# A change to a kernel

A Trainium2 kernel in Tile for eight cores. Each change is traced through the code before it is run; then its result is given, and at the end why.

## The inputs

From the reference program:

~~~python
kernel_name = 'mk_seq_preln_d1_jaxref_r8_98e748'
_drawn_inputs = setup_float32
def setup_float32(seed: int=0):
    np.random.seed(seed)
    _w = jnp.asarray
    def _L0_attn_setup():
        import jax, jax.numpy as jnp
        import numpy as np
        FEATS = 128
        HEAD = 16
        HEAD_DIM = FEATS // HEAD
        EPS = 1e-12
        def _l2norm(t):
            n = jnp.sqrt(jnp.sum(t * t, axis=-1, keepdims=True))
            return t / jnp.maximum(n, EPS)
        key = jax.random.key(0)
        ks = jax.random.split(key, 10)
        s = 0.02
        inp = {'x': jax.random.normal(ks[0], (4, 256, FEATS), dtype=jnp.float32), 'Wq': jax.random.normal(ks[1], (FEATS, FEATS), dtype=jnp.float32) * s, 'bq': jnp.zeros((FEATS,), dtype=jnp.float32), 'Wk': jax.random.normal(ks[2], (FEATS, FEATS), dtype=jnp.float32) * s, 'bk': jnp.zeros((FEATS,), dtype=jnp.float32), 'Wv': jax.random.normal(ks[3], (FEATS, FEATS), dtype=jnp.float32) * s, 'bv': jnp.zeros((FEATS,), dtype=jnp.float32), 'Wo': jax.random.normal(ks[4], (FEATS, FEATS), dtype=jnp.float32) * s, 'bo': jnp.zeros((FEATS,), dtype=jnp.float32), 'm': jnp.full((HEAD,), 0.5, dtype=jnp.float32)}
        return inp
    _L0_attn_in = _L0_attn_setup()
    def _L0_ffn_setup():
        import jax, jax.numpy as jnp
        import numpy as np
        B, S, H, E, K = (4, 256, 128, 8, 2)
        F = 4 * H
        key = jax.random.key(0)
        ks = jax.random.split(key, 6)
        s_h = 1.0 / np.sqrt(H)
        s_f = 1.0 / np.sqrt(F)
        return {'x': jax.random.normal(ks[0], (B, S, H), dtype=jnp.float32), 'Wg': jax.random.uniform(ks[1], (E, H), minval=-s_h, maxval=s_h, dtype=jnp.float32), 'w1': jax.random.uniform(ks[2], (E, H, F), minval=-s_h, maxval=s_h, dtype=jnp.float32), 'b1': jax.random.uniform(ks[3], (E, F), minval=-s_h, maxval=s_h, dtype=jnp.float32), 'w2': jax.random.uniform(ks[4], (E, F, H), minval=-s_f, maxval=s_f, dtype=jnp.float32), 'b2': jax.random.uniform(ks[5], (E, H), minval=-s_f, maxval=s_f, dtype=jnp.float32)}
    _L0_ffn_in = _L0_ffn_setup()
    _d = {'L0_attn_x': _L0_attn_in['x'], 'L0_attn_Wq': _L0_attn_in['Wq'], 'L0_attn_bq': _L0_attn_in['bq'], 'L0_attn_Wk': _L0_attn_in['Wk'], 'L0_attn_bk': _L0_attn_in['bk'], 'L0_attn_Wv': _L0_attn_in['Wv'], 'L0_attn_bv': _L0_attn_in['bv'], 'L0_attn_Wo': _L0_attn_in['Wo'], 'L0_attn_bo': _L0_attn_in['bo'], 'L0_attn_m': _L0_attn_in['m'], 'L0_ffn_Wg': _L0_ffn_in['Wg'], 'L0_ffn_w1': _L0_ffn_in['w1'], 'L0_ffn_b1': _L0_ffn_in['b1'], 'L0_ffn_w2': _L0_ffn_in['w2'], 'L0_ffn_b2': _L0_ffn_in['b2']}
    _x0 = _d['L0_attn_x']
    _d['L0_attn_x'] = jax.random.normal(jax.random.fold_in(jax.random.key(0), 1), (16, 256, 128), dtype=_x0.dtype)
    del _x0
    return _d
def setup_float32(seed=0):
    import zlib
    import numpy as np
    out = dict(_drawn_inputs(seed))
    spreads = {'L0_attn_bq': (0.0, 0.597),
     'L0_attn_bk': (0.0, 0.298),
     'L0_attn_bv': (0.0, 0.297),
     'L0_attn_bo': (0.0, 0.1),
     'L0_attn_m': (0.5, 0.6)}
    factors = {'L0_attn_Wk': 3.393, 'L0_attn_Wv': 3.557, 'L0_ffn_b1': 8.0, 'L0_ffn_b2': 6.768}
    for name, (base, spread) in spreads.items():
        noise = np.random.default_rng([zlib.crc32(name.encode()), seed]).standard_normal(out[name].shape)
        drawn = base * np.exp(spread * noise) if base else spread * noise
        out[name] = jnp.asarray(drawn.astype(out[name].dtype))
    for name, factor in factors.items():
        out[name] = (out[name] * factor).astype(out[name].dtype)
    return out
def setup_inputs():
    return {k: jnp.asarray(v).astype(jnp.bfloat16) for k, v in setup_float32(0).items()}
~~~

## The kernel

This version passes the check below.

~~~python
import concourse.bass as bass
import concourse.tile as tile
from concourse import mybir
from concourse.libnrt import PhysicalAddress, get_dma_mask_from_physical, logical_to_physical_core_id
F32 = mybir.dt.float32
BF = mybir.dt.bfloat16
ALU = mybir.AluOpType
ACTF = mybir.ActivationFunctionType
AX = mybir.AxisListType
ENG = mybir.EngineType
def input_shard_spec():
    return {"L0_attn_x": (("core_a", "core_b", "hbm"), None, None)}
def kernel(tc: tile.TileContext, ins: dict, outs: list) -> None:
    nc = tc.nc
    ins = {k: v[:] for k, v in ins.items()}
    out = outs[0][:]
    x = ins["L0_attn_x"]
    E, C = 8, 4
    ctx = []
    def pool(name, **kw):
        p = tc.tile_pool(name=name, **kw)
        ctx.append(p)
        return p.__enter__()
    cst = pool("cst", bufs=1)
    wk = pool("wk", bufs=2)
    gp = pool("gp", bufs=3)
    ps = pool("ps", bufs=2, space=bass.MemoryType.PSUM)
    every = cst.tile([128, 2, 8, 256], BF, name="every")
    ov = out.rearrange("(r b) (p j) f -> b p r (j f)", r=8, j=2)
    xt = cst.tile([128, 2, 2, 128], BF, name="xt")
    wkvq = cst.tile([128, 3, 128], BF, name="wkvq")
    bkvq = cst.tile([128, 3, 128], BF, name="bkvq")
    wo2 = cst.tile([128, 2, 128], BF, name="wo2")
    bo_bc = cst.tile([128, 128], BF, name="bo_bc")
    bo_col = cst.tile([128, 1], BF, name="bo_col")
    mcol = cst.tile([16, 1], BF, name="mcol")
    wg = cst.tile([8, 128], BF, name="wg")
    b2r = cst.tile([8, 128], BF, name="b2r")
    w1 = cst.tile([128, 8, 512], BF, name="w1")
    w1c = cst.tile([128, 8, 512], BF, name="w1c")
    w1p = cst.tile([128, 8, 512], BF, name="w1p")
    w2 = cst.tile([128, 8, 4, 128], BF, name="w2")
    w1v = ins["L0_ffn_w1"].rearrange("e h f -> h e f")
    w2v = ins["L0_ffn_w2"].rearrange("e (p c) h -> p e c h", c=4)
    xv = x.rearrange("b (p j) f -> p b j f", j=2)
    def bcast(name):
        return ins["L0_attn_" + name].unsqueeze(0).to_broadcast([128, 128])
    nc.sync.dma_start(out=xt[:, 0], in_=xv[:, 0])
    nc.sync.dma_start(out=wkvq[:, 0, :], in_=ins["L0_attn_Wk"])
    nc.sync.dma_start(out=wkvq[:, 1, :], in_=ins["L0_attn_Wv"])
    nc.sync.dma_start(out=bkvq[:, 0, :], in_=bcast("bk"))
    nc.sync.dma_start(out=bkvq[:, 1, :], in_=bcast("bv"))
    nc.sync.dma_start(out=xt[:, 1], in_=xv[:, 1])
    nc.sync.dma_start(out=wkvq[:, 2, :], in_=ins["L0_attn_Wq"])
    nc.sync.dma_start(out=bkvq[:, 2, :], in_=bcast("bq"))
    def load_w1(a, b):
        nc.sync.dma_start(out=w1[:, a:b, :], in_=w1v[:, a:b, :])
        nc.sync.dma_start(out=w1c[:, a:b, :], in_=w1v[127:128, a:b, :].to_broadcast([128, b - a, 512]))
    load_w1(0, 1)
    nc.sync.dma_start(out=wo2[:, 1, :], in_=ins["L0_attn_Wo"])
    load_w1(1, 2)
    nc.sync.dma_start(out=w1p[127:128, :, :], in_=ins["L0_ffn_b1"].unsqueeze(0))
    nc.sync.dma_start(out=w2[:, 0:2], in_=w2v[:, 0:2])
    load_w1(2, 4)
    nc.sync.dma_start(out=w2[:, 2:4], in_=w2v[:, 2:4])
    load_w1(4, 6)
    nc.sync.dma_start(out=w2[:, 4:6], in_=w2v[:, 4:6])
    load_w1(6, 8)
    nc.sync.dma_start(out=w2[:, 6:8], in_=w2v[:, 6:8])
    ones = cst.tile([128, 256], BF, name="ones")
    nc.vector.memset(ones[:], 1.0)
    ident = cst.tile([128, 128], BF, name="ident")
    nc.gpsimd.affine_select(out=ident[:], in_=ones[:, 0:128], pattern=[[1, 128]], compare_op=ALU.is_equal,
                            fill=0.0, base=0, channel_multiplier=-1)
    nc.gpsimd.dma_start(out=mcol[:], in_=ins["L0_attn_m"].unsqueeze(1))
    eh = cst.tile([16, 128], BF, name="eh")
    nc.gpsimd.affine_select(out=eh[:], in_=ones[0:16, 0:128], pattern=[[1, 128]], compare_op=ALU.is_ge,
                            fill=0.0, base=0, channel_multiplier=-8)
    nc.gpsimd.affine_select(out=eh[:], in_=eh[:], pattern=[[-1, 128]], compare_op=ALU.is_ge,
                            fill=0.0, base=7, channel_multiplier=8)
    nc.gpsimd.dma_start(out=bo_col[:], in_=ins["L0_attn_bo"].unsqueeze(1))
    nc.gpsimd.dma_start(out=bo_bc[:], in_=bcast("bo"))
    nc.gpsimd.dma_start(out=wg[:], in_=ins["L0_ffn_Wg"])
    nc.gpsimd.dma_start(out=b2r[:], in_=ins["L0_ffn_b2"])
    cen = cst.tile([128, 128], BF, name="cen")
    mean_m = cst.tile([128, 128], BF, name="mean_m")
    eps = cst.tile([128, 1], F32, name="eps")
    mhalf = cst.tile([128, 2], F32, name="mhalf")
    xT2 = [cst.tile([128, 256], BF, name=f"xT2{b}") for b in range(2)]
    smask = cst.tile([128, 128], F32, name="smask")
    wgt = cst.tile([128, 16], BF, name="wgt")
    th = cst.tile([16, 1], F32, name="th")
    sh = cst.tile([16, 1], F32, name="sh")
    esc = cst.tile([16, 128], BF, name="esc")
    wc = cst.tile([128, 3, 128], BF, name="wc")
    xbo = cst.tile([128, 2, 2, 128], F32, name="xbo")
    for b in range(2):
        nc.gpsimd.memset(xT2[b][:], 1.0)
    def misc(shape, dt, name):
        return ps.tile(shape, dt, name=name, tag="misc", bufs=2)
    def eo(shape, dt, name):
        return ps.tile(shape, dt, name=name, tag="eo", bufs=2)
    def prep(e):
        nc.gpsimd.tensor_tensor(w1p[0:127, e, :], w1[0:127, e, :], w1c[0:127, e, :], ALU.subtract)
    prep(0)
    prep(1)
    for b in range(2):
        nc.gpsimd.tensor_tensor(xbo[:, b], xt[:, b], bo_bc[:].unsqueeze(1).to_broadcast([128, 2, 128]), ALU.add)
    prep(2)
    prep(3)
    guard = tc.manual_schedule(engines={ENG.PE, ENG.Activation, ENG.DVE})
    guard.__enter__()
    nc.scalar.preload_act_table_set("natural_log_exp_and_others")
    nc.vector.memset(mean_m[:], 1.0 / 128)
    nc.vector.memset(eps[:], 1e-5)
    nc.vector.memset(mhalf[:], -0.5)
    nc.vector.tensor_scalar(cen[:], ident[:], -1.0 / 128, None, ALU.add)
    p_warm = eo([128, 256], F32, "p_warm")
    def fill(n, w=256):
        for _ in range(n):
            nc.tensor.matmul(p_warm[:, 0:w], ones[:, 0:128], ones[:, 0:w], start=True, stop=True)
    def head_scale_a():
        nc.scalar.activation(th[:], mcol[:], ACTF.Exp, scale=-1.0)
    def head_scale_b():
        nc.vector.tensor_scalar(th[:], th[:], 1.0, None, ALU.add)
        nc.vector.reciprocal(th[:], th[:])
    def head_scale_c():
        nc.scalar.activation(sh[:], th[:], ACTF.Exp, scale=-5.545177444479562)
    def head_scale_d():
        nc.vector.tensor_scalar(esc[:], eh[:], sh[:], None, ALU.mult)
        p_m = misc([128, 128], F32, "p_m")
        nc.tensor.matmul(p_m[:], esc[:], eh[:], start=True, stop=True)
        nc.vector.tensor_copy(smask[:], p_m[:])
    def wo_center():
        st = wk.tile([128, 6], F32, name="st_wo")
        mv = wk.tile([128, 2], F32, name="mv_wo")
        nc.vector.bn_stats(out=st[:], in_=wo2[:, 1, :])
        nc.vector.bn_aggr(out=mv[:], in_=st[:])
        nc.vector.tensor_scalar(wo2[:, 0, :], wo2[:, 1, :], mv[:, 0:1], None, ALU.subtract)
    def gate_w():
        wgc = wk.tile([8, 128], F32, name="wgc")
        wgh = wk.tile([8, 2, 128], BF, name="wgh")
        w127 = wk.tile([8, 1], F32, name="w127")
        p_wg = misc([128, 16], BF, "p_wg")
        nc.vector.tensor_copy(w127[:], wg[:, 127:128])
        nc.vector.tensor_scalar(wgc[:], wg[:], w127[:], None, ALU.subtract)
        nc.vector.tensor_copy(wgh[:, 0, :], wgc[:])
        nc.vector.tensor_tensor(wgh[:, 1, :], wgc[:], wgh[:, 0, :], ALU.subtract)
        for i in range(2):
            nc.tensor.transpose(p_wg[:, i * 8 : (i + 1) * 8], wgh[:, i, :], ident[:8, :8])
        nc.vector.tensor_copy(wgt[:], p_wg[:])
    S = [dict(), dict()]
    def stats(b):
        s = S[b]
        st = wk.tile([128, 2, 6], F32, name="st1")
        mv = wk.tile([128, 2, 2], F32, name="mv1")
        for j in range(2):
            nc.vector.bn_stats(out=st[:, j, :], in_=xt[:, b, j, :])
        for j in range(2):
            nc.vector.bn_aggr(out=mv[:, j, :], in_=st[:, j, :])
        s.update(mv=mv)
    def tp1(b):
        xT = wk.tile([128, 256], BF, name="xT")
        p_t = misc([128, 256], BF, "p_t")
        for j in range(2):
            nc.tensor.transpose(p_t[:, j * 128 : (j + 1) * 128], xt[:, b, j, :], ident[:])
        nc.scalar.copy(xT[:], p_t[:])
        S[b].update(xT=xT)
    def stds(b):
        s = S[b]
        lnv = wk.tile([128, 2], F32, name="lnv")
        std = wk.tile([128, 2], F32, name="std")
        rstd = wk.tile([128, 2], F32, name="rstd")
        nc.scalar.activation(lnv[:], s["mv"][:, :, 1], ACTF.Ln, bias=eps[:])
        nc.scalar.activation(std[:], lnv[:], ACTF.Exp, scale=0.5)
        nc.scalar.activation(rstd[:], lnv[:], ACTF.Exp, scale=-0.5)
        s.update(std=std, rstd=rstd)
    p_wc = [None]
    def wc_kv():
        p_wc[0] = eo([128, 3, 128], F32, "p_wc")
        for i in range(2):
            nc.tensor.matmul(p_wc[0][:, i, :], cen[:], wkvq[:, i, :], start=True, stop=True)
        nc.vector.tensor_copy(wc[:, 0:2, :], p_wc[0][:, 0:2, :])
    def wc_q():
        nc.tensor.matmul(p_wc[0][:, 2, :], cen[:], wkvq[:, 2, :], start=True, stop=True)
        nc.vector.tensor_copy(wc[:, 2, :], p_wc[0][:, 2, :])
    def main_mm(b, lo, hi):
        s = S[b]
        if "pk" not in s:
            s["pk"] = ps.tile([128, 2, 512], F32, name="pk", tag="h", bufs=2)
        for j in range(2):
            nc.tensor.matmul(s["pk"][:, j, lo * 128 : hi * 128], s["xT"][:, j * 128 : (j + 1) * 128], wc[:, lo:hi, :],
                             start=True, stop=False)
    def diag(b):
        s = S[b]
        dg = wk.tile([128, 2, 128], BF, name="dg")
        cl = wk.tile([128, 2], F32, name="cl")
        for j in range(2):
            nc.vector.tensor_scalar(dg[:, j, :], ident[:], s["std"][:, j : j + 1], None, ALU.mult)
        nc.vector.tensor_scalar(cl[:], s["rstd"][:], 1e12, None, ALU.mult)
        s.update(dg=dg, cl=cl)
    def bias_mm(b, lo, hi):
        s = S[b]
        for j in range(2):
            nc.tensor.matmul(s["pk"][:, j, lo * 128 : hi * 128], s["dg"][:, j, :], bkvq[:, lo:hi, :],
                             start=False, stop=True)
    def norm_sq(b, i, nm):
        s = S[b]
        sq = wk.tile([128, 2, 128], F32, name="sq" + nm)
        nc.scalar.activation(sq[:], s["pk"][:, :, i * 128 : (i + 1) * 128], ACTF.Square)
        s["sq" + nm] = sq
    def norm_red(b, nm):
        s = S[b]
        ss = wk.tile([128, 2, 16], F32, name="ss" + nm)
        nc.vector.tensor_reduce(ss[:], s["sq" + nm][:].rearrange("p t (h d) -> p t h d", d=8), AX.X, ALU.add)
        s["ss" + nm] = ss
    def norm_rs(b, nm):
        ss = S[b]["ss" + nm]
        nc.scalar.activation(ss[:], ss[:], ACTF.Ln)
        nc.scalar.activation(ss[:], ss[:], ACTF.Exp, scale=-0.5)
    def norm_mul(b, i, nm):
        s = S[b]
        o = wk.tile([128, 2, 128], BF, name=nm + "h")
        for j in range(2):
            nc.vector.scalar_tensor_tensor(
                o[:, j, :].rearrange("p (h d) -> p h d", d=8),
                s["ss" + nm][:, j, :].unsqueeze(2).to_broadcast([128, 16, 8]), s["cl"][:, j : j + 1],
                s["pk"][:, j, i * 128 : (i + 1) * 128].rearrange("p (h d) -> p h d", d=8), ALU.min, ALU.mult)
        s[nm + "h"] = o
    def vcopy(b, j):
        s = S[b]
        if j == 0:
            s["vv"] = wk.tile([128, 2, 128], BF, name="vv")
        nc.scalar.activation(s["vv"][:, j, :], s["pk"][:, j, 128:256], ACTF.Copy, scale=s["rstd"][:, j : j + 1])
    def q_tp(b):
        s = S[b]
        qT = wk.tile([128, 256], BF, name="qT")
        p_qt = misc([128, 256], BF, "p_qt")
        for j in range(2):
            nc.tensor.transpose(p_qt[:, j * 128 : (j + 1) * 128], s["qh"][:, j, :], ident[:])
        nc.vector.tensor_copy(qT[:], p_qt[:])
        s["qT"] = qT
    def vk(b):
        s = S[b]
        vkm = wk.tile([128, 128], BF, name="vkm")
        s["p_vm"] = eo([128, 3, 128], F32, "p_vm")
        for j in range(2):
            nc.tensor.matmul(s["p_vm"][:, 0, :], s["vv"][:, j, :], s["kh"][:, j, :], start=(j == 0), stop=(j == 1))
        nc.vector.tensor_tensor(vkm[:], s["p_vm"][:, 0, :], smask[:], ALU.mult)
        s["vkm"] = vkm
    def m_a():
        s = S[0]
        mb = wk.tile([128, 2, 128], BF, name="mb")
        nc.tensor.matmul(s["p_vm"][:, 1:3, :], s["vkm"][:], wo2[:], start=True, stop=True)
        nc.scalar.copy(mb[:, 0, :], s["p_vm"][:, 1, :])
        s["mb"] = mb
    def yt_pre():
        s = S[0]
        s["p_yt"] = misc([128, 2, 256], F32, "p_yt")
        nc.tensor.matmul(s["p_yt"][:, 0, :], cen[:], s["xT"][:], start=True, stop=False)
        nc.tensor.matmul(s["p_yt"][:, 0, :], cen[:], bo_col[:].to_broadcast([128, 256]), start=False, stop=False)
    def yt():
        s = S[0]
        sq = wk.tile([128, 256], BF, name="sqy")
        s["sqy"] = sq
        nc.tensor.matmul(s["p_yt"][:, 0, :], s["mb"][:, 0, :], s["qT"][:], start=False, stop=True)
        nc.scalar.activation(sq[:], s["p_yt"][:, 0, :], ACTF.Square)
        nc.vector.tensor_copy(s["mb"][:, 1, :], s["p_vm"][:, 2, :])
    def ln2_a():
        s = S[0]
        rt = wk.tile([128, 256], F32, name="rt")
        nc.tensor.matmul(s["p_yt"][:, 1, :], mean_m[:], s["sqy"][:], start=True, stop=True)
        nc.scalar.activation(rt[:], s["p_yt"][:, 1, :], ACTF.Ln, bias=eps[:])
        nc.scalar.activation(rt[:], rt[:], ACTF.Exp, scale=-0.5)
        nc.scalar.preload_act_table_set("gelu_and_others")
        nc.vector.tensor_tensor(xT2[0][0:127, :], s["p_yt"][0:127, 0, :], rt[0:127, :], ALU.mult)
    def m_b():
        s = S[1]
        mb = wk.tile([128, 2, 128], BF, name="mb")
        nc.tensor.matmul(s["p_vm"][:, 2, :], s["vkm"][:], wo2[:, 1, :], start=True, stop=True)
        nc.vector.tensor_copy(mb[:, 1, :], s["p_vm"][:, 2, :])
        s["mb"] = mb
    def y_mm(b, p, stop):
        s = S[b]
        for j in range(2):
            nc.tensor.matmul(p[:, j, :], s["qT"][:, j * 128 : (j + 1) * 128], s["mb"][:, 1, :], start=True, stop=stop)
    def ln2_b():
        s = S[1]
        st = wk.tile([128, 2, 6], F32, name="st2")
        mv = wk.tile([128, 2, 2], F32, name="mv2")
        rs = wk.tile([128, 2], F32, name="rs2")
        x1s = wk.tile([128, 2, 128], F32, name="x1s")
        p_y = misc([128, 2, 128], F32, "p_y")
        y_mm(1, p_y, True)
        nc.vector.tensor_tensor(x1s[:], p_y[:], xbo[:, 1], ALU.add)
        for j in range(2):
            nc.vector.bn_stats(out=st[:, j, :], in_=x1s[:, j, :])
        for j in range(2):
            nc.vector.bn_aggr(out=mv[:, j, :], in_=st[:, j, :])
        nc.vector.tensor_scalar(rs[:], mv[:, :, 1], 1e-5, None, ALU.add)
        nc.gpsimd.tensor_tensor(rs[:], rs[:], mhalf[:], ALU.pow)
        s.update(x1s=x1s, mv=mv, rs=rs)
    def ln2_b2():
        s = S[1]
        x1s, mv, rs = s["x1s"], s["mv"], s["rs"]
        xh = wk.tile([128, 2, 128], BF, name="xh2")
        for j in range(2):
            nc.vector.tensor_scalar(xh[:, j, :], x1s[:, j, :], mv[:, j, 0:1], rs[:, j : j + 1], ALU.subtract, ALU.mult)
        s["xh"] = xh
    def ln2_b3():
        p_t2 = misc([128, 256], BF, "p_t2")
        for j in range(2):
            nc.tensor.transpose(p_t2[:, j * 128 : (j + 1) * 128], S[1]["xh"][:, j, :], ident[:])
        nc.vector.tensor_copy(xT2[1][0:127, :], p_t2[0:127, :])
    def gate_a(b):
        s = S[b]
        p_g = misc([128, 2, 8], F32, "p_g")
        for j in range(2):
            for i in range(2):
                nc.tensor.matmul(p_g[:, j, :], xT2[b][:, j * 128 : (j + 1) * 128], wgt[:, i * 8 : (i + 1) * 8],
                                 start=(i == 0), stop=(i == 1))
        mx = wk.tile([128, 2, 8], F32, name="mx")
        msk = wk.tile([128, 2, 8], F32, name="msk")
        d = wk.tile([128, 2, 8], F32, name="d")
        t = wk.tile([128, 2, 8], F32, name="t")
        for j in range(2):
            nc.vector.max(out=mx[:, j, :], in_=p_g[:, j, :])
        nc.vector.tensor_tensor(d[:], p_g[:], mx[:, :, 0:1].to_broadcast([128, 2, 8]), ALU.subtract)
        nc.vector.tensor_tensor(msk[:], p_g[:], mx[:, :, 1:2].to_broadcast([128, 2, 8]), ALU.is_ge)
        nc.scalar.activation(t[:], d[:], ACTF.Tanh, scale=0.5)
        s.update(msk=msk, t=t, d=d)
    def gate_b(b):
        s = S[b]
        msk, t, d = s["msk"], s["t"], s["d"]
        sm = wk.tile([128, 2], F32, name="sm")
        gate = wk.tile([128, 2, 8], F32, name="gate")
        gbf = wk.tile([128, 2, 8], BF, name="gbf")
        gT = wk.tile([8, 256], BF, name="gT")
        nc.vector.tensor_scalar(d[:], t[:], -1.0, 1.0, ALU.mult, ALU.add)
        nc.vector.reciprocal(d[:], d[:])
        nc.vector.scalar_tensor_tensor(d[:], t[:], 1.0, d[:], ALU.add, ALU.mult)
        nc.vector.tensor_reduce(sm[:], d[:], AX.X, ALU.add)
        nc.vector.reciprocal(sm[:], sm[:])
        nc.vector.tensor_tensor(d[:], d[:], msk[:], ALU.mult)
        nc.vector.tensor_tensor(gate[:], d[:], sm[:].unsqueeze(2).to_broadcast([128, 2, 8]), ALU.mult)
        nc.vector.tensor_copy(gbf[:], gate[:])
        s.update(gate=gate, gbf=gbf, gT=gT)
    def gate_c(b):
        s = S[b]
        p_gt = misc([8, 256], BF, "p_gt")
        for j in range(2):
            nc.tensor.transpose(p_gt[:, j * 128 : (j + 1) * 128], s["gbf"][:, j, :], ident[:])
        nc.vector.tensor_copy(s["gT"][:], p_gt[:])
        p_b2 = misc([128, 2, 128], F32, "p_b2")
        if b == 0:
            s["x1s"] = wk.tile([128, 2, 128], F32, name="x1s")
        for j in range(2):
            if b == 0:
                nc.tensor.matmul(p_b2[:, j, :], s["qT"][:, j * 128 : (j + 1) * 128], s["mb"][:, 1, :],
                                 start=True, stop=False)
            nc.tensor.matmul(p_b2[:, j, :], s["gT"][:, j * 128 : (j + 1) * 128], b2r[:], start=(b == 1), stop=True)
        nc.vector.tensor_tensor(s["x1s"][:], p_b2[:], xbo[:, 0] if b == 0 else s["x1s"][:], ALU.add)
    w1x = w1p[:].rearrange("h e (p c) -> h e c p", c=4)
    def up(b, e):
        p_h = ps.tile([128, 4, 256], F32, name="p_h", tag="h", bufs=2)
        for c in range(C):
            nc.tensor.matmul(p_h[:, c, :], w1x[:, e, c, :], xT2[b][:], start=True, stop=True)
        g = gp.tile([128, 4, 256], BF, name="g")
        nc.scalar.activation(g[:], p_h[:], ACTF.Gelu)
        return g
    def down(b, e, g):
        s = S[b]
        p_e = ps.tile([128, 2, 128], F32, name="p_e", tag="eo", bufs=2)
        for j in range(2):
            for c in range(C):
                nc.tensor.matmul(p_e[:, j, :], g[:, c, j * 128 : (j + 1) * 128], w2[:, e, c, :],
                                 start=(c == 0), stop=(c == C - 1))
        for j in range(2):
            dst = s["mine"] if e == E - 1 else s["x1s"]
            nc.vector.scalar_tensor_tensor(dst[:, j, :], p_e[:, j, :], s["gate"][:, j, e : e + 1], s["x1s"][:, j, :],
                                           ALU.mult, ALU.add)
    def send(b, cc, sem):
        mine = S[b]["mine"]
        for arm in tc.SwitchCoreId([ENG.Pool, ENG.SP], n=256):
            rank = arm.logical % 8
            base = arm.logical - rank
            if rank == 0:
                total = 0
                for r in range(1, 8):
                    src = logical_to_physical_core_id(base + r, arm.node_id_4, trn_type="TRN2")
                    total += bin(get_dma_mask_from_physical(src, arm.pa.phys)).count("1")
                nc.sync.dma_start(out=ov[b, :, 0, :], in_=mine[:].rearrange("p j f -> p (j f)"))
                cc.wait_entry_barrier(synchronizes=[every[:, b, 1:8, :]])
                cc.wait_inc(sem, total, acquire=[every[:, b, 1:8, :]])
                nc.sync.dma_start(out=ov[b, :, 1:8, :], in_=every[:, b, 1:8, :])
            else:
                dst = logical_to_physical_core_id(base, arm.node_id_4, trn_type="TRN2")
                pa = PhysicalAddress.from_phys(dst)
                cc.remote_dma(every[:, b, rank, :], mine[:].rearrange("p j f -> p (j f)"), remote_sem=sem,
                              pid=pa.pnc, routing_id=pa.rid,
                              dma_engine_mask=get_dma_mask_from_physical(arm.pa.phys, dst))
    for b in range(2):
        S[b]["mine"] = cst.tile([128, 2, 128], BF, name=f"mine{b}")
    with tc.collective(replica_groups=[list(range(8))], shared_outs=[every[:]], sems=2) as cc:
        fill(8)
        stats(0)
        tp1(0)
        stds(0)
        wc_kv()
        fill(2)
        main_mm(0, 0, 2)
        diag(0)
        bias_mm(0, 0, 2)
        norm_sq(0, 0, "k")
        tp1(1)
        stats(1)
        head_scale_a()
        norm_red(0, "k")
        head_scale_b()
        vcopy(0, 0)
        wc_q()
        norm_rs(0, "k")
        stds(1)
        main_mm(0, 2, 3)
        bias_mm(0, 2, 3)
        main_mm(1, 0, 3)
        diag(1)
        norm_mul(0, 0, "k")
        vcopy(0, 1)
        head_scale_c()
        norm_sq(0, 2, "q")
        bias_mm(1, 0, 3)
        yt_pre()
        head_scale_d()
        norm_sq(1, 0, "k")
        vk(0)
        norm_red(0, "q")
        wo_center()
        norm_rs(0, "q")
        norm_mul(0, 2, "q")
        m_a()
        q_tp(0)
        yt()
        norm_red(1, "k")
        norm_rs(1, "k")
        norm_sq(1, 2, "q")
        norm_red(1, "q")
        norm_rs(1, "q")
        ln2_a()
        norm_mul(1, 0, "k")
        vcopy(1, 0)
        vcopy(1, 1)
        gate_w()
        for e in range(4, 8):
            prep(e)
        g = up(0, 0)
        gate_a(0)
        vk(1)
        norm_mul(1, 2, "q")
        gate_b(0)
        q_tp(1)
        m_b()
        g1 = up(0, 1)
        gate_c(0)
        ln2_b()
        steps = [(b, e) for b in range(2) for e in range(E)]
        gs = [g, g1]
        for i, (b, e) in enumerate(steps):
            if i == 1:
                ln2_b2()
            if i == 2:
                ln2_b3()
            if i == 3:
                gate_a(1)
            if i == 4:
                gate_b(1)
            if i == 5:
                gate_c(1)
            if i + 1 >= len(gs) and i + 1 < len(steps):
                gs.append(up(*steps[i + 1]))
            down(b, e, gs[i])
            if e == E - 1:
                send(b, cc, cc.sems[b])
    guard.__exit__(None, None, None)
    for p in reversed(ctx):
        p.__exit__(None, None, None)
~~~

## The check

Each version is built for the chip and then run in the instruction-level simulator with its race detector on. The run must end, and the outputs must be finite and agree with the reference within bounds. A version can fail by a data race, a semaphore race, a deadlock, NaN or inf, wrong values, a read of memory that it has not written, or a refusal by the build. The simulator fills memory that was never written with NaN and refuses most reads of bytes that still belong to an earlier tile. Tile gives a tile its slot at its first write; tiles of one tag take their slots in the order in which the code first writes them, while other ready work may be reordered; a deadlock over slots is found when the kernel is built.

## Change 1, to the kernel above

~~~diff
--- before.py
+++ after.py
@@ -28,8 +28,8 @@
     every = cst.tile([128, 2, 8, 256], BF, name="every")
     ov = out.rearrange("(r b) (p j) f -> b p r (j f)", r=8, j=2)
     xt = cst.tile([128, 2, 2, 128], BF, name="xt")
-    wkvq = cst.tile([128, 3, 128], BF, name="wkvq")
-    bkvq = cst.tile([128, 3, 128], BF, name="bkvq")
+    wkqv = cst.tile([128, 3, 128], BF, name="wkqv")
+    bkqv = cst.tile([128, 3, 128], BF, name="bkqv")
     wo2 = cst.tile([128, 2, 128], BF, name="wo2")
     bo_bc = cst.tile([128, 128], BF, name="bo_bc")
     bo_col = cst.tile([128, 1], BF, name="bo_col")
@@ -46,18 +46,18 @@
     def bcast(name):
         return ins["L0_attn_" + name].unsqueeze(0).to_broadcast([128, 128])
     nc.sync.dma_start(out=xt[:, 0], in_=xv[:, 0])
-    nc.sync.dma_start(out=wkvq[:, 0, :], in_=ins["L0_attn_Wk"])
-    nc.sync.dma_start(out=wkvq[:, 1, :], in_=ins["L0_attn_Wv"])
-    nc.sync.dma_start(out=bkvq[:, 0, :], in_=bcast("bk"))
-    nc.sync.dma_start(out=bkvq[:, 1, :], in_=bcast("bv"))
+    nc.sync.dma_start(out=wkqv[:, 0, :], in_=ins["L0_attn_Wk"])
+    nc.sync.dma_start(out=wkqv[:, 1, :], in_=ins["L0_attn_Wq"])
+    nc.sync.dma_start(out=bkqv[:, 0, :], in_=bcast("bk"))
+    nc.sync.dma_start(out=bkqv[:, 1, :], in_=bcast("bq"))
     nc.sync.dma_start(out=xt[:, 1], in_=xv[:, 1])
-    nc.sync.dma_start(out=wkvq[:, 2, :], in_=ins["L0_attn_Wq"])
-    nc.sync.dma_start(out=bkvq[:, 2, :], in_=bcast("bq"))
+    nc.sync.dma_start(out=wkqv[:, 2, :], in_=ins["L0_attn_Wv"])
+    nc.sync.dma_start(out=bkqv[:, 2, :], in_=bcast("bv"))
+    nc.sync.dma_start(out=wo2[:, 1, :], in_=ins["L0_attn_Wo"])
     def load_w1(a, b):
         nc.sync.dma_start(out=w1[:, a:b, :], in_=w1v[:, a:b, :])
         nc.sync.dma_start(out=w1c[:, a:b, :], in_=w1v[127:128, a:b, :].to_broadcast([128, b - a, 512]))
     load_w1(0, 1)
-    nc.sync.dma_start(out=wo2[:, 1, :], in_=ins["L0_attn_Wo"])
     load_w1(1, 2)
     nc.sync.dma_start(out=w1p[127:128, :, :], in_=ins["L0_ffn_b1"].unsqueeze(0))
     nc.sync.dma_start(out=w2[:, 0:2], in_=w2v[:, 0:2])
@@ -67,20 +67,24 @@
     nc.sync.dma_start(out=w2[:, 4:6], in_=w2v[:, 4:6])
     load_w1(6, 8)
     nc.sync.dma_start(out=w2[:, 6:8], in_=w2v[:, 6:8])
+    guard = tc.manual_schedule(engines={ENG.PE, ENG.Activation, ENG.DVE, ENG.Pool})
+    guard.__enter__()
+    nc.scalar.preload_act_table_set("natural_log_exp_and_others")
     ones = cst.tile([128, 256], BF, name="ones")
-    nc.vector.memset(ones[:], 1.0)
+    nc.vector.memset(ones[:, 0:128], 1.0)
+    nc.vector.memset(ones[:, 128:256], 1.0)
     ident = cst.tile([128, 128], BF, name="ident")
     nc.gpsimd.affine_select(out=ident[:], in_=ones[:, 0:128], pattern=[[1, 128]], compare_op=ALU.is_equal,
                             fill=0.0, base=0, channel_multiplier=-1)
-    nc.gpsimd.dma_start(out=mcol[:], in_=ins["L0_attn_m"].unsqueeze(1))
     eh = cst.tile([16, 128], BF, name="eh")
     nc.gpsimd.affine_select(out=eh[:], in_=ones[0:16, 0:128], pattern=[[1, 128]], compare_op=ALU.is_ge,
                             fill=0.0, base=0, channel_multiplier=-8)
     nc.gpsimd.affine_select(out=eh[:], in_=eh[:], pattern=[[-1, 128]], compare_op=ALU.is_ge,
                             fill=0.0, base=7, channel_multiplier=8)
+    nc.gpsimd.dma_start(out=mcol[:], in_=ins["L0_attn_m"].unsqueeze(1))
     nc.gpsimd.dma_start(out=bo_col[:], in_=ins["L0_attn_bo"].unsqueeze(1))
+    nc.gpsimd.dma_start(out=wg[:], in_=ins["L0_ffn_Wg"])
     nc.gpsimd.dma_start(out=bo_bc[:], in_=bcast("bo"))
-    nc.gpsimd.dma_start(out=wg[:], in_=ins["L0_ffn_Wg"])
     nc.gpsimd.dma_start(out=b2r[:], in_=ins["L0_ffn_b2"])
     cen = cst.tile([128, 128], BF, name="cen")
     mean_m = cst.tile([128, 128], BF, name="mean_m")
@@ -94,8 +98,9 @@
     esc = cst.tile([16, 128], BF, name="esc")
     wc = cst.tile([128, 3, 128], BF, name="wc")
     xbo = cst.tile([128, 2, 2, 128], F32, name="xbo")
-    for b in range(2):
-        nc.gpsimd.memset(xT2[b][:], 1.0)
+    nc.gpsimd.memset(xT2[0][:], 1.0)
+    xbo_add = lambda b: nc.gpsimd.tensor_tensor(
+        xbo[:, b], xt[:, b], bo_bc[:].unsqueeze(1).to_broadcast([128, 2, 128]), ALU.add)
     def misc(shape, dt, name):
         return ps.tile(shape, dt, name=name, tag="misc", bufs=2)
     def eo(shape, dt, name):
@@ -103,14 +108,11 @@
     def prep(e):
         nc.gpsimd.tensor_tensor(w1p[0:127, e, :], w1[0:127, e, :], w1c[0:127, e, :], ALU.subtract)
     prep(0)
+    xbo_add(0)
     prep(1)
-    for b in range(2):
-        nc.gpsimd.tensor_tensor(xbo[:, b], xt[:, b], bo_bc[:].unsqueeze(1).to_broadcast([128, 2, 128]), ALU.add)
     prep(2)
+    xbo_add(1)
     prep(3)
-    guard = tc.manual_schedule(engines={ENG.PE, ENG.Activation, ENG.DVE})
-    guard.__enter__()
-    nc.scalar.preload_act_table_set("natural_log_exp_and_others")
     nc.vector.memset(mean_m[:], 1.0 / 128)
     nc.vector.memset(eps[:], 1e-5)
     nc.vector.memset(mhalf[:], -0.5)
@@ -128,27 +130,31 @@
         nc.scalar.activation(sh[:], th[:], ACTF.Exp, scale=-5.545177444479562)
     def head_scale_d():
         nc.vector.tensor_scalar(esc[:], eh[:], sh[:], None, ALU.mult)
-        p_m = misc([128, 128], F32, "p_m")
-        nc.tensor.matmul(p_m[:], esc[:], eh[:], start=True, stop=True)
-        nc.vector.tensor_copy(smask[:], p_m[:])
-    def wo_center():
-        st = wk.tile([128, 6], F32, name="st_wo")
-        mv = wk.tile([128, 2], F32, name="mv_wo")
-        nc.vector.bn_stats(out=st[:], in_=wo2[:, 1, :])
-        nc.vector.bn_aggr(out=mv[:], in_=st[:])
-        nc.vector.tensor_scalar(wo2[:, 0, :], wo2[:, 1, :], mv[:, 0:1], None, ALU.subtract)
-    def gate_w():
-        wgc = wk.tile([8, 128], F32, name="wgc")
-        wgh = wk.tile([8, 2, 128], BF, name="wgh")
-        w127 = wk.tile([8, 1], F32, name="w127")
-        p_wg = misc([128, 16], BF, "p_wg")
+        S[0]["p_m"] = eo([128, 128], F32, "p_m")
+        nc.tensor.matmul(S[0]["p_m"][:], esc[:], eh[:], start=True, stop=True)
+    def head_scale_e():
+        nc.vector.tensor_copy(smask[:], S[0]["p_m"][:])
+    st_wo = cst.tile([128, 6], F32, name="st_wo")
+    mv_wo = cst.tile([128, 2], F32, name="mv_wo")
+    def wo_a():
+        nc.vector.bn_stats(out=st_wo[:], in_=wo2[:, 1, :])
+        nc.vector.bn_aggr(out=mv_wo[:], in_=st_wo[:])
+    def wo_b():
+        nc.vector.tensor_scalar(wo2[:, 0, :], wo2[:, 1, :], mv_wo[:, 0:1], None, ALU.subtract)
+    wgc = cst.tile([8, 128], F32, name="wgc")
+    wgh = cst.tile([8, 2, 128], BF, name="wgh")
+    w127 = cst.tile([8, 1], F32, name="w127")
+    def gate_w_a():
         nc.vector.tensor_copy(w127[:], wg[:, 127:128])
         nc.vector.tensor_scalar(wgc[:], wg[:], w127[:], None, ALU.subtract)
         nc.vector.tensor_copy(wgh[:, 0, :], wgc[:])
         nc.vector.tensor_tensor(wgh[:, 1, :], wgc[:], wgh[:, 0, :], ALU.subtract)
+    def gate_w_b():
+        S[0]["p_wg"] = misc([128, 16], BF, "p_wg")
         for i in range(2):
-            nc.tensor.transpose(p_wg[:, i * 8 : (i + 1) * 8], wgh[:, i, :], ident[:8, :8])
-        nc.vector.tensor_copy(wgt[:], p_wg[:])
+            nc.tensor.transpose(S[0]["p_wg"][:, i * 8 : (i + 1) * 8], wgh[:, i, :], ident[:8, :8])
+    def gate_w_c():
+        nc.vector.tensor_copy(wgt[:], S[0]["p_wg"][:])
     S = [dict(), dict()]
     def stats(b):
         s = S[b]
@@ -160,29 +166,30 @@
             nc.vector.bn_aggr(out=mv[:, j, :], in_=st[:, j, :])
         s.update(mv=mv)
     def tp1(b):
-        xT = wk.tile([128, 256], BF, name="xT")
-        p_t = misc([128, 256], BF, "p_t")
-        for j in range(2):
-            nc.tensor.transpose(p_t[:, j * 128 : (j + 1) * 128], xt[:, b, j, :], ident[:])
-        nc.scalar.copy(xT[:], p_t[:])
-        S[b].update(xT=xT)
+        S[b]["xT"] = wk.tile([128, 256], BF, name="xT")
+        S[b]["p_t"] = misc([128, 256], BF, "p_t")
+        for j in range(2):
+            nc.tensor.transpose(S[b]["p_t"][:, j * 128 : (j + 1) * 128], xt[:, b, j, :], ident[:])
+    def tp1_copy(b):
+        nc.scalar.copy(S[b]["xT"][:], S[b]["p_t"][:])
     def stds(b):
         s = S[b]
-        lnv = wk.tile([128, 2], F32, name="lnv")
-        std = wk.tile([128, 2], F32, name="std")
-        rstd = wk.tile([128, 2], F32, name="rstd")
-        nc.scalar.activation(lnv[:], s["mv"][:, :, 1], ACTF.Ln, bias=eps[:])
-        nc.scalar.activation(std[:], lnv[:], ACTF.Exp, scale=0.5)
-        nc.scalar.activation(rstd[:], lnv[:], ACTF.Exp, scale=-0.5)
-        s.update(std=std, rstd=rstd)
+        s["lnv"] = wk.tile([128, 2], F32, name="lnv")
+        s["std"] = wk.tile([128, 2], F32, name="std")
+        nc.scalar.activation(s["lnv"][:], s["mv"][:, :, 1], ACTF.Ln, bias=eps[:])
+        nc.scalar.activation(s["std"][:], s["lnv"][:], ACTF.Exp, scale=0.5)
+    def rstds(b):
+        s = S[b]
+        s["rstd"] = wk.tile([128, 2], F32, name="rstd")
+        nc.scalar.activation(s["rstd"][:], s["lnv"][:], ACTF.Exp, scale=-0.5)
     p_wc = [None]
-    def wc_kv():
+    def wc_kq():
         p_wc[0] = eo([128, 3, 128], F32, "p_wc")
         for i in range(2):
-            nc.tensor.matmul(p_wc[0][:, i, :], cen[:], wkvq[:, i, :], start=True, stop=True)
+            nc.tensor.matmul(p_wc[0][:, i, :], cen[:], wkqv[:, i, :], start=True, stop=True)
         nc.vector.tensor_copy(wc[:, 0:2, :], p_wc[0][:, 0:2, :])
-    def wc_q():
-        nc.tensor.matmul(p_wc[0][:, 2, :], cen[:], wkvq[:, 2, :], start=True, stop=True)
+    def wc_v():
+        nc.tensor.matmul(p_wc[0][:, 2, :], cen[:], wkqv[:, 2, :], start=True, stop=True)
         nc.vector.tensor_copy(wc[:, 2, :], p_wc[0][:, 2, :])
     def main_mm(b, lo, hi):
         s = S[b]
@@ -193,61 +200,63 @@
                              start=True, stop=False)
     def diag(b):
         s = S[b]
-        dg = wk.tile([128, 2, 128], BF, name="dg")
-        cl = wk.tile([128, 2], F32, name="cl")
-        for j in range(2):
-            nc.vector.tensor_scalar(dg[:, j, :], ident[:], s["std"][:, j : j + 1], None, ALU.mult)
-        nc.vector.tensor_scalar(cl[:], s["rstd"][:], 1e12, None, ALU.mult)
-        s.update(dg=dg, cl=cl)
+        s["dg"] = wk.tile([128, 2, 128], BF, name="dg")
+        for j in range(2):
+            nc.vector.tensor_scalar(s["dg"][:, j, :], ident[:], s["std"][:, j : j + 1], None, ALU.mult)
+    def clamp(b):
+        s = S[b]
+        s["cl"] = wk.tile([128, 2], F32, name="cl")
+        nc.vector.tensor_scalar(s["cl"][:], s["rstd"][:], 1e12, None, ALU.mult)
     def bias_mm(b, lo, hi):
         s = S[b]
         for j in range(2):
-            nc.tensor.matmul(s["pk"][:, j, lo * 128 : hi * 128], s["dg"][:, j, :], bkvq[:, lo:hi, :],
+            nc.tensor.matmul(s["pk"][:, j, lo * 128 : hi * 128], s["dg"][:, j, :], bkqv[:, lo:hi, :],
                              start=False, stop=True)
-    def norm_sq(b, i, nm):
-        s = S[b]
-        sq = wk.tile([128, 2, 128], F32, name="sq" + nm)
-        nc.scalar.activation(sq[:], s["pk"][:, :, i * 128 : (i + 1) * 128], ACTF.Square)
-        s["sq" + nm] = sq
-    def norm_red(b, nm):
-        s = S[b]
-        ss = wk.tile([128, 2, 16], F32, name="ss" + nm)
-        nc.vector.tensor_reduce(ss[:], s["sq" + nm][:].rearrange("p t (h d) -> p t h d", d=8), AX.X, ALU.add)
-        s["ss" + nm] = ss
-    def norm_rs(b, nm):
-        ss = S[b]["ss" + nm]
+    def norm_sq(b):
+        s = S[b]
+        s["sq"] = wk.tile([128, 2, 256], F32, name="sq")
+        s["ss"] = wk.tile([128, 2, 32], F32, name="ss")
+        for j in range(2):
+            nc.scalar.activation(s["sq"][:, j, :], s["pk"][:, j, 0:256], ACTF.Square)
+    def norm_red(b):
+        s = S[b]
+        for j in range(2):
+            nc.vector.tensor_reduce(s["ss"][:, j, :], s["sq"][:, j, :].rearrange("p (h d) -> p h d", d=8), AX.X, ALU.add)
+    def norm_rs(b):
+        ss = S[b]["ss"]
         nc.scalar.activation(ss[:], ss[:], ACTF.Ln)
         nc.scalar.activation(ss[:], ss[:], ACTF.Exp, scale=-0.5)
-    def norm_mul(b, i, nm):
-        s = S[b]
-        o = wk.tile([128, 2, 128], BF, name=nm + "h")
-        for j in range(2):
-            nc.vector.scalar_tensor_tensor(
-                o[:, j, :].rearrange("p (h d) -> p h d", d=8),
-                s["ss" + nm][:, j, :].unsqueeze(2).to_broadcast([128, 16, 8]), s["cl"][:, j : j + 1],
-                s["pk"][:, j, i * 128 : (i + 1) * 128].rearrange("p (h d) -> p h d", d=8), ALU.min, ALU.mult)
-        s[nm + "h"] = o
+    def norm_mul(b, i, j):
+        s = S[b]
+        nm = "kh" if i == 0 else "qh"
+        if j == 0:
+            s[nm] = wk.tile([128, 2, 128], BF, name=nm)
+        nc.vector.scalar_tensor_tensor(
+            s[nm][:, j, :].rearrange("p (h d) -> p h d", d=8),
+            s["ss"][:, j, i * 16 : (i + 1) * 16].unsqueeze(2).to_broadcast([128, 16, 8]), s["cl"][:, j : j + 1],
+            s["pk"][:, j, i * 128 : (i + 1) * 128].rearrange("p (h d) -> p h d", d=8), ALU.min, ALU.mult)
     def vcopy(b, j):
         s = S[b]
         if j == 0:
             s["vv"] = wk.tile([128, 2, 128], BF, name="vv")
-        nc.scalar.activation(s["vv"][:, j, :], s["pk"][:, j, 128:256], ACTF.Copy, scale=s["rstd"][:, j : j + 1])
+        nc.scalar.activation(s["vv"][:, j, :], s["pk"][:, j, 256:384], ACTF.Copy, scale=s["rstd"][:, j : j + 1])
     def q_tp(b):
         s = S[b]
-        qT = wk.tile([128, 256], BF, name="qT")
-        p_qt = misc([128, 256], BF, "p_qt")
-        for j in range(2):
-            nc.tensor.transpose(p_qt[:, j * 128 : (j + 1) * 128], s["qh"][:, j, :], ident[:])
-        nc.vector.tensor_copy(qT[:], p_qt[:])
-        s["qT"] = qT
+        s["qT"] = wk.tile([128, 256], BF, name="qT")
+        s["p_qt"] = misc([128, 256], BF, "p_qt")
+        for j in range(2):
+            nc.tensor.transpose(s["p_qt"][:, j * 128 : (j + 1) * 128], s["qh"][:, j, :], ident[:])
+    def q_copy(b):
+        nc.vector.tensor_copy(S[b]["qT"][:], S[b]["p_qt"][:])
     def vk(b):
         s = S[b]
-        vkm = wk.tile([128, 128], BF, name="vkm")
         s["p_vm"] = eo([128, 3, 128], F32, "p_vm")
         for j in range(2):
             nc.tensor.matmul(s["p_vm"][:, 0, :], s["vv"][:, j, :], s["kh"][:, j, :], start=(j == 0), stop=(j == 1))
-        nc.vector.tensor_tensor(vkm[:], s["p_vm"][:, 0, :], smask[:], ALU.mult)
-        s["vkm"] = vkm
+    def vk_mask(b):
+        s = S[b]
+        s["vkm"] = wk.tile([128, 128], BF, name="vkm")
+        nc.vector.tensor_tensor(s["vkm"][:], s["p_vm"][:, 0, :], smask[:], ALU.mult)
     def m_a():
         s = S[0]
         mb = wk.tile([128, 2, 128], BF, name="mb")
@@ -265,14 +274,12 @@
         s["sqy"] = sq
         nc.tensor.matmul(s["p_yt"][:, 0, :], s["mb"][:, 0, :], s["qT"][:], start=False, stop=True)
         nc.scalar.activation(sq[:], s["p_yt"][:, 0, :], ACTF.Square)
-        nc.vector.tensor_copy(s["mb"][:, 1, :], s["p_vm"][:, 2, :])
     def ln2_a():
         s = S[0]
         rt = wk.tile([128, 256], F32, name="rt")
         nc.tensor.matmul(s["p_yt"][:, 1, :], mean_m[:], s["sqy"][:], start=True, stop=True)
         nc.scalar.activation(rt[:], s["p_yt"][:, 1, :], ACTF.Ln, bias=eps[:])
         nc.scalar.activation(rt[:], rt[:], ACTF.Exp, scale=-0.5)
-        nc.scalar.preload_act_table_set("gelu_and_others")
         nc.vector.tensor_tensor(xT2[0][0:127, :], s["p_yt"][0:127, 0, :], rt[0:127, :], ALU.mult)
     def m_b():
         s = S[1]
@@ -329,37 +336,47 @@
         nc.vector.tensor_tensor(msk[:], p_g[:], mx[:, :, 1:2].to_broadcast([128, 2, 8]), ALU.is_ge)
         nc.scalar.activation(t[:], d[:], ACTF.Tanh, scale=0.5)
         s.update(msk=msk, t=t, d=d)
-    def gate_b(b):
-        s = S[b]
-        msk, t, d = s["msk"], s["t"], s["d"]
-        sm = wk.tile([128, 2], F32, name="sm")
-        gate = wk.tile([128, 2, 8], F32, name="gate")
-        gbf = wk.tile([128, 2, 8], BF, name="gbf")
-        gT = wk.tile([8, 256], BF, name="gT")
+    def gate_b1(b):
+        s = S[b]
+        s["sm"] = wk.tile([128, 2], F32, name="sm")
+        s["gate"] = wk.tile([128, 2, 8], F32, name="gate")
+        s["gbf"] = wk.tile([128, 2, 8], BF, name="gbf")
+        s["gT"] = wk.tile([8, 256], BF, name="gT")
+        d, t = s["d"], s["t"]
         nc.vector.tensor_scalar(d[:], t[:], -1.0, 1.0, ALU.mult, ALU.add)
         nc.vector.reciprocal(d[:], d[:])
+    def gate_b2(b):
+        s = S[b]
+        d, t = s["d"], s["t"]
         nc.vector.scalar_tensor_tensor(d[:], t[:], 1.0, d[:], ALU.add, ALU.mult)
-        nc.vector.tensor_reduce(sm[:], d[:], AX.X, ALU.add)
-        nc.vector.reciprocal(sm[:], sm[:])
-        nc.vector.tensor_tensor(d[:], d[:], msk[:], ALU.mult)
-        nc.vector.tensor_tensor(gate[:], d[:], sm[:].unsqueeze(2).to_broadcast([128, 2, 8]), ALU.mult)
-        nc.vector.tensor_copy(gbf[:], gate[:])
-        s.update(gate=gate, gbf=gbf, gT=gT)
+        nc.vector.tensor_reduce(s["sm"][:], d[:], AX.X, ALU.add)
+    def gate_b3(b):
+        s = S[b]
+        d = s["d"]
+        nc.vector.reciprocal(s["sm"][:], s["sm"][:])
+        nc.vector.tensor_tensor(d[:], d[:], s["msk"][:], ALU.mult)
+        nc.vector.tensor_tensor(s["gate"][:], d[:], s["sm"][:].unsqueeze(2).to_broadcast([128, 2, 8]), ALU.mult)
+    def gate_b4(b):
+        s = S[b]
+        nc.vector.tensor_copy(s["gbf"][:], s["gate"][:])
+    def x1_a():
+        s = S[0]
+        s["x1s"] = wk.tile([128, 2, 128], F32, name="x1s")
+        p_y = misc([128, 2, 128], F32, "p_y")
+        y_mm(0, p_y, True)
+        nc.vector.tensor_tensor(s["x1s"][:], p_y[:], xbo[:, 0], ALU.add)
     def gate_c(b):
         s = S[b]
         p_gt = misc([8, 256], BF, "p_gt")
         for j in range(2):
             nc.tensor.transpose(p_gt[:, j * 128 : (j + 1) * 128], s["gbf"][:, j, :], ident[:])
         nc.vector.tensor_copy(s["gT"][:], p_gt[:])
+    def gate_d(b):
+        s = S[b]
         p_b2 = misc([128, 2, 128], F32, "p_b2")
-        if b == 0:
-            s["x1s"] = wk.tile([128, 2, 128], F32, name="x1s")
-        for j in range(2):
-            if b == 0:
-                nc.tensor.matmul(p_b2[:, j, :], s["qT"][:, j * 128 : (j + 1) * 128], s["mb"][:, 1, :],
-                                 start=True, stop=False)
-            nc.tensor.matmul(p_b2[:, j, :], s["gT"][:, j * 128 : (j + 1) * 128], b2r[:], start=(b == 1), stop=True)
-        nc.vector.tensor_tensor(s["x1s"][:], p_b2[:], xbo[:, 0] if b == 0 else s["x1s"][:], ALU.add)
+        for j in range(2):
+            nc.tensor.matmul(p_b2[:, j, :], s["gT"][:, j * 128 : (j + 1) * 128], b2r[:], start=True, stop=True)
+        nc.vector.tensor_tensor(s["x1s"][:], p_b2[:], s["x1s"][:], ALU.add)
     w1x = w1p[:].rearrange("h e (p c) -> h e c p", c=4)
     def up(b, e):
         p_h = ps.tile([128, 4, 256], F32, name="p_h", tag="h", bufs=2)
@@ -405,77 +422,113 @@
         fill(8)
         stats(0)
         tp1(0)
+        tp1_copy(0)
         stds(0)
-        wc_kv()
+        rstds(0)
+        wc_kq()
         fill(2)
         main_mm(0, 0, 2)
         diag(0)
+        clamp(0)
+        head_scale_a()
+        stats(1)
+        head_scale_b()
         bias_mm(0, 0, 2)
-        norm_sq(0, 0, "k")
         tp1(1)
-        stats(1)
-        head_scale_a()
-        norm_red(0, "k")
-        head_scale_b()
-        vcopy(0, 0)
-        wc_q()
-        norm_rs(0, "k")
-        stds(1)
+        wc_v()
+        tp1_copy(1)
         main_mm(0, 2, 3)
         bias_mm(0, 2, 3)
-        main_mm(1, 0, 3)
+        norm_sq(0)
+        head_scale_c()
+        stds(1)
+        norm_red(0)
+        vcopy(0, 0)
+        vcopy(0, 1)
+        norm_rs(0)
+        rstds(1)
+        head_scale_d()
+        wo_a()
         diag(1)
-        norm_mul(0, 0, "k")
-        vcopy(0, 1)
-        head_scale_c()
-        norm_sq(0, 2, "q")
-        bias_mm(1, 0, 3)
+        main_mm(1, 0, 2)
+        fill(2)
+        bias_mm(1, 0, 2)
+        main_mm(1, 2, 3)
+        bias_mm(1, 2, 3)
         yt_pre()
-        head_scale_d()
-        norm_sq(1, 0, "k")
+        head_scale_e()
+        wo_b()
+        norm_mul(0, 0, 0)
+        norm_mul(0, 0, 1)
+        norm_sq(1)
+        fill(2)
         vk(0)
-        norm_red(0, "q")
-        wo_center()
-        norm_rs(0, "q")
-        norm_mul(0, 2, "q")
+        norm_mul(0, 1, 0)
+        norm_mul(0, 1, 1)
+        vk_mask(0)
+        q_tp(0)
+        q_copy(0)
         m_a()
-        q_tp(0)
+        fill(2)
         yt()
-        norm_red(1, "k")
-        norm_rs(1, "k")
-        norm_sq(1, 2, "q")
-        norm_red(1, "q")
-        norm_rs(1, "q")
+        nc.vector.tensor_copy(S[0]["mb"][:, 1, :], S[0]["p_vm"][:, 2, :])
+        norm_red(1)
+        norm_rs(1)
+        gate_w_a()
+        fill(2)
         ln2_a()
-        norm_mul(1, 0, "k")
+        nc.scalar.preload_act_table_set("gelu_and_others")
+        gate_w_b()
+        fill(4)
         vcopy(1, 0)
         vcopy(1, 1)
-        gate_w()
+        clamp(1)
+        gate_w_c()
+        nc.gpsimd.memset(xT2[1][:], 1.0)
         for e in range(4, 8):
             prep(e)
+        gate_a(0)
         g = up(0, 0)
-        gate_a(0)
+        norm_mul(1, 0, 0)
+        norm_mul(1, 0, 1)
+        gate_b1(0)
         vk(1)
-        norm_mul(1, 2, "q")
-        gate_b(0)
+        norm_mul(1, 1, 0)
+        gate_b2(0)
+        norm_mul(1, 1, 1)
+        gate_b3(0)
+        g1 = up(0, 1)
+        x1_a()
+        vk_mask(1)
         q_tp(1)
+        q_copy(1)
         m_b()
-        g1 = up(0, 1)
-        gate_c(0)
-        ln2_b()
+        gate_b4(0)
         steps = [(b, e) for b in range(2) for e in range(E)]
         gs = [g, g1]
         for i, (b, e) in enumerate(steps):
             if i == 1:
+                gate_c(0)
+            if i == 2:
+                gate_d(0)
+            if i == 3:
+                ln2_b()
+            if i == 4:
                 ln2_b2()
-            if i == 2:
+            if i == 5:
                 ln2_b3()
-            if i == 3:
+            if i == 6:
                 gate_a(1)
-            if i == 4:
-                gate_b(1)
-            if i == 5:
+            if i == 7:
+                gate_b1(1)
+                gate_b2(1)
+            if i == 8:
+                gate_b3(1)
+                gate_b4(1)
+            if i == 9:
                 gate_c(1)
+            if i == 10:
+                gate_d(1)
             if i + 1 >= len(gs) and i + 1 < len(steps):
                 gs.append(up(*steps[i + 1]))
             down(b, e, gs[i])
~~~

### Trace

1. The diff, in order.
   - `wkvq`/`bkvq` become `wkqv`/`bkqv`: slot 1 is now q and slot 2 is v. The Wo load moves earlier on SP.
   - The guard opens before `ones` and adds Pool. `ones` is written in two halves. The Pool DMAs are reordered.
   - `xT2[1]`'s memset moves late. `xbo` adds interleave with `prep`.
   - `p_m` moves from tag `misc` to `eo`. `wo_*` and `gate_w_*` are split, with scratch in `cst`.
   - Copies are split from transposes, `rstds` from `stds`, and `clamp` from `diag`.
   - k and q norms merge: `sq` [128,2,256], `ss` [128,2,32].
   - `gate_b` is split in four. `x1_a` is new. `gate_d` now adds only the b2 term.
   - Call order changes, with new `fill` calls and later steps for batch 1.

2. Is the new k, q, v order consistent? `wkqv[:, 1, :]` takes Wq and `bkqv[:, 1, :]` takes bq; slot 2 takes Wv and bv. `wc[:, 0:2, :]` therefore holds k and q, and `wc[:, 2, :]` holds v. `norm_mul` with i=0 reads pk columns 0:128 with ss 0:16. With i=1 it reads 128:256 with ss 16:32 and writes `qh`. `vcopy` reads 256:384. The 256 squared columns reduce in eights to 32 sums. Every index agrees.

3. Do the accumulation groups in `pk` survive? Each j row is 512 fp32, one bank. For batch 0, `main_mm(0, 0, 2)` opens and `bias_mm(0, 0, 2)` closes with no start in those banks between. `main_mm(0, 2, 3)` then starts in the same bank. The Trainium skill's PSUM page states that such a start clears the bits of the whole bank but not its data. The k and q group is already complete, so its values stay readable, and `bias_mm(0, 2, 3)` follows directly. For batch 1, a `fill(2)` falls between the first pair, but it writes `p_warm` in another bank. No group is cut.

4. `p_yt[:, 0, :]` opens in `yt_pre` and closes in `yt`. Between them PE writes `p_warm`, `p_vm` and `p_qt`, all other tiles in other banks. `ln2_a` starts `p_yt[:, 1, :]` only after the closing matmul, so the sum stands.

5. Can `eo`, two slots, deadlock now that `p_warm` lives much longer? First writes run p_warm, p_wc, p_m, p_vm(0), p_vm(1), p_e.
   - p_m needs p_wc gone; its last reader is the copy in `wc_v`, earlier in the code.
   - p_vm(0) needs p_m gone; `head_scale_e()` stands before `vk(0)`.
   - The last fill is `fill(4)`, ahead of `vk(1)`, so p_vm(1) can have p_warm's slot. p_vm(0) is finished too after the `mb[:, 1, :]` copy.
   - p_e(0) takes the other slot; p_e(1) follows the p_vm(1) copy in `m_b()`.

   Every release precedes the claim in code order, so no cycle forms.

6. `misc`, two slots: p_t(0), p_t(1), p_yt, p_qt(0), p_wg, p_g(0), p_y, p_qt(1), then one at a time. p_yt takes p_t(0)'s slot after `tp1_copy(0)`. While p_yt is held until `ln2_a`, only p_qt(0) is claimed, in p_t(1)'s place. `p_wg` comes after `q_copy(0)`, and p_g(0) after `ln2_a`. p_y waits on `gate_w_c`, already issued, and p_qt(1) on `gate_a(0)`'s readers. The chain closes.

7. `h`, two slots of two banks: `up(0, 0)` needs pk(0); its last readers are `vcopy(0, 1)` and `norm_mul(0, 1, 1)`, both earlier. `up(0, 1)` stands after `norm_mul(1, 1, 1)`, pk(1)'s last reader. PSUM is 2 + 2 + 4 = 8 banks, exactly the eight present.

8. Does Pool in program order block something? Its compute, DMAs and sends come in this order: two selects into `eh` after `ident`, small DMAs, memset, prep 0 to 3 with the two `xbo` adds, memset `xT2[1]`, prep 4 to 7, the pow in `ln2_b` at i=3, and the sends at i=7 and i=15. The preps wait on SP loads alone, which depend on no compute. The pow waits on DVE work issued before it. No Pool compute follows that a blocked send could starve. The second select reads the first one's `eh`, a dependency Tile tracks. How the builder treats `SwitchCoreId` with Pool under the guard is not printed.

9. Is anything read before it is written? `ones[:, 0:w]` with w=256 is covered by both memsets. `ident` reads only the first half. `rstd(0)` precedes `clamp(0)`; `clamp(1)` precedes `norm_mul(1, 0, 0)`. `wo_b` precedes `m_a`, which reads both halves of `wo2`. `wgt` comes from `gate_w_c`, ahead of `gate_a(0)`. Row 127 of `xT2[1]` comes from the late memset, which precedes `ln2_b3` at i=5 and `up(1, 0)`, issued at i=7. `S` is bound before any helper that uses it runs. All have writers.

10. Does splitting the b2 term change the sum?
    - Batch 0: `x1_a` writes x1s = y + xbo, using `mb[:, 1, :]` copied after `yt()`. Steps 0 and 1 accumulate, and `gate_d(0)` adds b2 at i=2, after `gate_c(0)` at i=1.
    - Middle trip: `ln2_b` creates x1s(1) at i=3 and `ln2_b2` reads it at i=4, before any `down(1, ·)`.
    - `gate_b3(1)` runs at i=8 ahead of `down(1, 0)`, so `gate` exists. `gate_d(1)` at i=10 adds b2 before `down(1, 2)`.
    - Last trip: i=15 reads x1s(1) and writes `mine`.

    Addition in another order leaves only fp32 rounding.

11. Do `wk` tags with two slots get a third tile? `sq`, `ss`, `kh`, `qh`, `x1s`, `mb` and the gate tiles are each made once per batch. `g` has three slots: at i=1 the third is `up(0, 2)`, after `down(0, 0)`. The merged `sq` takes the space of the old pair.

12. Activation sets: Ln and Exp all precede `preload_act_table_set("gelu_and_others")`, including `norm_rs(1)` and `ln2_a`. Afterwards come Copy, Tanh and Gelu, the same functions as followed it before.

13. Weighing: data flow, groups, slots and order all close. The riskiest new access is `p_m` in `eo` beside a long-lived `p_warm`, closed by `head_scale_e()` standing before `vk(0)`. The remaining doubt is the collective switch on a manually ordered Pool. A pass is the forecast.

Verdict before the run: it passes the check (chance of passing: 87 in 100).

### Result

The version passed the check.

## Why change 1 passed

A near version deadlocked:

~~~text
concourse.bass_interp.DeadlockException: Deadlock detected!
Tile p_wg_344 (needed by I-345, InstMatmult from kernel.py::155) is waiting for a slot of tag 'eo' of pool 'ps' (bufs=2); all of that tag's slots are held by p_vm_307, p_warm_184.
If the tiles on a line above must be live at the same time, raise bufs= for their tag or give some of them another tag.
Core 0, ins I-346, InstMatmult from kernel.py::155 deadlocked waiting for instruction I-345, InstMatmult from kernel.py::155 to start in instruction I-346
Core 0, ins I-347, InstMatmult from kernel.py::123 deadlocked waiting for instruction I-346, InstMatmult from kernel.py::155 to start in instruction I-347
[cut]
~~~

From that version to this one:

~~~diff
--- before.py
+++ after.py
@@ -151,5 +151,5 @@
         nc.vector.tensor_tensor(wgh[:, 1, :], wgc[:], wgh[:, 0, :], ALU.subtract)
     def gate_w_b():
-        S[0]["p_wg"] = eo([128, 16], BF, "p_wg")
+        S[0]["p_wg"] = misc([128, 16], BF, "p_wg")
         for i in range(2):
             nc.tensor.transpose(S[0]["p_wg"][:, i * 8 : (i + 1) * 8], wgh[:, i, :], ident[:8, :8])
@@ -472,4 +472,5 @@
         fill(2)
         yt()
+        nc.vector.tensor_copy(S[0]["mb"][:, 1, :], S[0]["p_vm"][:, 2, :])
         norm_red(1)
         norm_rs(1)
@@ -498,5 +499,4 @@
         gate_b3(0)
         g1 = up(0, 1)
-        nc.vector.tensor_copy(S[0]["mb"][:, 1, :], S[0]["p_vm"][:, 2, :])
         x1_a()
         vk_mask(1)
~~~

The easiest place to break was the two slots of tag `eo`. The change keeps `p_warm` alive through every `fill`, up to `fill(4)`, which stands after `gate_w_b()`. It therefore holds one `eo` slot all that time, and `p_wc`, `p_m` and `p_vm` of batch 0 must pass through the other one in turn.

A further `eo` tile before `fill(4)` would need `p_vm`'s slot, so it would need `p_vm`'s last reader to come first. In the near version `p_wg` was such a tile: `eo([128, 16], BF, "p_wg")`. Both `p_warm`'s later fill and `p_vm`'s last reader, the copy into `S[0]["mb"][:, 1, :]`, stood after it. That copy came only after `g1 = up(0, 1)`. The message names exactly these holders, `p_vm_307` and `p_warm_184`, and shows a later PE instruction queued behind the blocked transpose.

Here `misc([128, 16], BF, "p_wg")` takes `p_wg` out of that tag, and the copy right after `yt()` ends `p_vm` early. In `misc`, `p_yt` holds one slot until `ln2_a()`, and `p_qt` is finished at `q_copy(0)`, so `p_wg` finds room. The rule, from the message and the stated slot order, is that, when all slots of the tag are held, a tile's slot must come from a tile whose last use does not itself wait for the new tile, directly or behind other work in a fixed engine order. Whether either line alone would suffice was not run.

The trace in hindsight. The forecast was right. Step 5 decided it: it named the long life of `p_warm`, took `fill(4)` as its end and the copy into `mb[:, 1, :]` as the end of batch 0's `p_vm`. Step 6 closed `p_wg`.

Step 12 is true as well: "Afterwards come Copy, Tanh and Gelu, the same functions as followed it before". In the old order the Ln and Exp of `norm_rs(1, "q")` also preceded the preload, and two Copy calls followed, so the list holds for both; the words stand as true. 

Step 8 left the `SwitchCoreId` arms under a Pool guard open as unprinted builder behaviour; the pass settles that for the check, not for the chip.

To carry over. When a scratch PSUM tile's uses are spread further down a manually ordered kernel, list the other first writes of its tag before its last use, and check that each one's slot comes from a tile whose last use is issued earlier.
